# A change to a kernel

A Trainium2 kernel in raw Bass. Each change is traced through the code before it is run; then its result is given, and at the end why.

## The inputs

From the reference program:

~~~python
kernel_name = 'mk_sandwich_d2_jaxref_r8_966fe1'
~~~

The reference program's inputs, by name, type and shape:

~~~text
L0_attn_hidden_states: float32 [2, 512, 512]
L0_attn_W_in: float32 [2048, 512]
L0_attn_conv_w: float32 [1024, 4]
L0_attn_conv_b: float32 [1024]
L0_attn_W_x: float32 [64, 1024]
L0_attn_W_dt: float32 [1024, 32]
L0_attn_b_dt: float32 [1024]
L0_attn_A_log: float32 [1024, 16]
L0_attn_D: float32 [1024]
L0_attn_W_out: float32 [512, 1024]
L0_ffn_gate_qweight: int32 [64, 1376]
L0_ffn_gate_scales: float16 [4, 1376]
L0_ffn_gate_zeros: int32 [4, 172]
L0_ffn_up_qweight: int32 [64, 1376]
L0_ffn_up_scales: float16 [4, 1376]
L0_ffn_up_zeros: int32 [4, 172]
L0_ffn_down_qweight: int32 [172, 512]
L0_ffn_down_scales: float16 [11, 512]
L0_ffn_down_zeros: int32 [11, 64]
L1_attn_Wq: float32 [512, 16, 32]
L1_attn_bq: float32 [16, 32]
L1_attn_Wk: float32 [512, 16, 1]
L1_attn_bk: float32 [16, 1]
L1_attn_Wv: float32 [512, 16, 1]
L1_attn_bv: float32 [16, 1]
L1_ffn_gate_w: float32 [512, 8]
L1_ffn_up_w: float32 [512, 1024]
L1_ffn_down_w: float32 [1024, 512]
L1_ffn_fc1_w: float32 [512, 256]
L1_ffn_fc2_w: float32 [256, 512]
L1_ffn_expert_w: float32 [256, 256]
L1_ffn_ln_gamma: float32 [512]
L1_ffn_ln_beta: float32 [512]
~~~

## The kernel

This version passes the check below. Parts that the changes do not touch are left out, as marked.

~~~python
import numpy as np
import concourse.bass as bass
from concourse import mybir
from contextlib import ExitStack
T = 256
NCH = 4
HALO = 4
FT = 11
FW = [128] * 10 + [96]
def sandwich_program(nc, d, out, scr_b, scr_gu, scr_dn):
    F32 = mybir.dt.float32
    F16 = mybir.dt.float16
    I32 = mybir.dt.int32
    ALU = mybir.AluOpType
    ACT = mybir.ActivationFunctionType
    AX = mybir.AxisListType
    mult, add, sub = ALU.mult, ALU.add, ALU.subtract
    ctx = ExitStack()
    with ctx:
        def flat(deps):
            for x in deps:
                if x is None:
                    continue
                if isinstance(x, (list, tuple)):
                    yield from flat(x)
                else:
                    yield x
        program = []
        stream = ["pre"]
        class Instruction:
            def __init__(self, engine, sem, step, deps, ns, call, wait_ns):
                self.engine, self.sem, self.step = engine, sem, step
                self.deps = list(flat(deps))
                self.ns, self.call, self.wait_ns = ns, call, wait_ns
                self.stream = stream[0]
                self.value = None
                self.end = None
                program.append(self)
        def width(ap):
            n = 1
            for x in ap.shape[1:]:
                n *= x
            return n
        class Engine:
            def __init__(self, eng, name, price):
                self.eng = eng
                self.sem = Counter(name) if name else None
                self.price = price
                self.free_at = 0.0
                self.seen = {}
            def __call__(self, deps, fn, *a, **k):
                def call():
                    return fn(*a, **k)
                return Instruction(self, self.sem, 1, deps, self.price(fn.__name__, a, k), call, 0)
        class Counter:
            def __init__(self, name):
                self.handle = ctx.enter_context(nc.semaphore(name))
                self.n = 0
        def pe_price(fn, a, k):
            n = width(a[-1] if fn == "matmul" else a[0])
            return max(1.67 * n, 213) if fn == "matmul" else 108
        def act_price(fn, a, k):
            return 200 + 0.84 * width(a[0])
        def dve_price(fn, a, k):
            return 90 + 1.04 * width(a[1] if fn in ("bn_stats", "tensor_reduce") else a[0])
        def pool_price(fn, a, k):
            return 140 + (165 if ALU.pow in a else 2.1) * width(a[0])
        pe = Engine(nc.tensor, "s_pe", pe_price)
        act = Engine(nc.scalar, "s_act", act_price)
        dve = Engine(nc.vector, "s_dve", dve_price)
        pool = Engine(nc.gpsimd, "s_pool", pool_price)
        sp = Engine(nc.sync, None, None)
        class DmaSem:
            def __init__(self, name):
                self.sem = Counter(name)
            def start(self, q, deps, o, i):
                def call():
                    return q.eng.dma_start(o, i)
                return Instruction(q, self.sem, 16, deps, 60, call, 2000 + width(o) * 2.5)
        def emit(i):
            want = {}
            for p in i.deps:
                if p.value > want.get(p.sem, 0):
                    want[p.sem] = p.value
            for sem, value in want.items():
                if i.engine.seen.get(sem, 0) < value:
                    i.engine.eng.wait_ge(sem.handle, value)
                    i.engine.seen[sem] = value
            i.call().then_inc(i.sem.handle, i.step)
            i.sem.n += i.step
            i.value = i.sem.n
        def emit_all(rank):
            queues = {}
            for i in program:
                queues.setdefault((i.engine, i.stream), []).append(i)
            at = dict.fromkeys(queues, 0)
            left = len(program)
            while left:
                best = None
                for key, q in queues.items():
                    if at[key] == len(q):
                        continue
                    i = q[at[key]]
                    if any(p.end is None for p in i.deps):
                        continue
                    start = max([i.engine.free_at] + [p.end + 60 for p in i.deps])
                    order = (start, rank[i.stream])
                    if best is None or order < best[0]:
                        best = (order, key, i)
                (start, _), key, i = best
                i.engine.free_at = start + i.ns
                i.end = start + i.ns + i.wait_ns
                emit(i)
                at[key] += 1
                left -= 1
        AR = ctx.enter_context(nc.sbuf_tensor("arena", [128, 52736], F32))
        top = [0]
        def alloc(n):
            o = top[0]
            top[0] += n
            assert top[0] <= 52736, top[0]
            return AR[:, o:o + n]
        def v3(ap, a):
            return ap.rearrange("p (a b) -> p a b", a=a)
        def bc(ap, n):
            s = list(ap.shape)
            return ap.unsqueeze(len(s)).broadcast_to(s + [n])
        class Slot:
            def __init__(self, ap):
                self.ap = ap
                self.free = []
                self.held = False
            def put(self, *readers):
                self.free = list(readers)
                self.held = False
        class Ring:
            def __init__(self, aps):
                self.slots = [Slot(a) for a in aps]
                self.i = 0
            def take(self):
                for _ in self.slots:
                    s = self.slots[self.i % len(self.slots)]
                    self.i += 1
                    if not s.held:
                        s.held = True
                        return s
                raise RuntimeError("every slot is held")
        ident = alloc(128)
# ... lines 149 to 172 left out
        small_top = [0]
        def small(n):
            o = small_top[0]
            small_top[0] += n
            assert small_top[0] <= 1400
            return smalls[:, o:o + n]
        X1 = [v3(alloc(2048), 8) for _ in range(2)]
        SG = [v3(alloc(2048), 8) for _ in range(2)]
        scan_base = top[0]
        DT = [v3(alloc(1024), 4) for _ in range(2)]
        XP = [v3(alloc(1024), 4) for _ in range(2)]
        BR = [alloc(256) for _ in range(4)]
        HT = [alloc(256) for _ in range(8)]
        DBU = [v3(alloc(512), 2) for _ in range(4)]
        ACC = v3(alloc(1024), 2)
        TMP = [alloc(512) for _ in range(2)]
        XTP = v3(alloc(4 * (T + HALO)), 4)
        XIN = v3(alloc(1024), 2)
        WA = alloc(8 * 512)
        scan_end = top[0]
        banks = [ctx.enter_context(nc.psum_tensor(f"bank{i}", [128, 512], F32))[:, :] for i in range(8)]
        A_ring = Ring(banks[0:2])
        H_ring = Ring(banks[2:4])
        GA = Ring(banks[4:6])
        tmp_ring = Ring(TMP)
        dbu_ring = Ring(DBU)
        h_ring = Ring(HT)
        class Place:
            def __init__(self, name, take, banks):
                self.X = v3(take(1024), 2)
                self.XT = v3(take(1024), 4)
                self.IN = v3(take(2816), 11)
                self.A16 = v3(take(512).bitcast(F16), 2)
                self.Z = v3(take(1024), 2)
                self.XN = Ring([take(512) for _ in range(2)])
                self.TMP = Ring([take(512) for _ in range(2)])
                self.GU = [v3(take(1024), 8) for _ in range(4)]
                self.WR = [take(512) for _ in range(8)]
                self.G = Ring(banks)
                self.s_gu = [DmaSem(f"s_{name}gu{i}") for i in range(4)]
                self.s_wr = [DmaSem(f"s_{name}wr{i}") for i in range(8)]
                self.s_x = [DmaSem(f"s_{name}x{i}") for i in range(2)]
                self.s_out = [DmaSem(f"s_{name}out{i}") for i in range(2)]
                self.gu_read = []
                self.wr_read = []
                self.x_tok = [[], []]
                self.x_free = [[], []]
                self.xt_free = []
                self.in_free = []
                self.z_free = []
        post_base = top[0]
        PA = Place("a", alloc, banks[6:8])
        later = [scan_base]
        def take_later(n):
            later[0] += n
            assert later[0] <= scan_end
            return AR[:, later[0] - n:later[0]]
        PB = Place("b", take_later, banks[0:4])
        s_x0 = [DmaSem(f"s_xin{i}") for i in range(2)]
        xin_free = []
        def load_x(c):
            return [s_x0[i].start(sp, [xin_free], XIN[:, i, :], d["x"][(c * 2 + i) * 128:(c * 2 + i + 1) * 128, :])
                    for i in range(2)]
        s_wa = [DmaSem(f"s_wa{i}") for i in range(8)]
        wa_read = []
        def wa_block(src, a):
            i = len(wa_read)
            w = v3(WA[:, i % 8 * 512:i % 8 * 512 + 512], a)
            s = stream[0]
            stream[0] = "load"
            tok = s_wa[i % 8].start(sp, [wa_read[i - 8]] if i >= 8 else [], w, src)
            stream[0] = s
            return w, tok
        xin = {0: load_x(0)}
        tok_id = DmaSem("s_ident").start(sp, [], ident, d["ident"])
        consts = []
        for ap, name in ((cw, "conv_w"), (cb, "conv_b"), (WxT, "W_x"), (WdtT[:32], "W_dt"),
                         (bdt, "b_dt"), (Dv, "D"), (Alog, "A_log")):
            consts.append(DmaSem("s_" + name).start(sp, [], ap, d[name]))
        t_half = dve([], nc.vector.memset, mhalf, -0.5)
        t_cw = [dve([consts], nc.vector.tensor_scalar, cwh, cw, 0.5, 1.0, mult, mult),
# ... lines 254 to 256 left out
        t_a = dve([t], nc.vector.tensor_scalar, Aneg, Alog, -1.0, 1.0, mult, mult)
        def ln_stats(srcs, deps, half=False):
            n = len(srcs)
            st = v3(small(6 * n), n)
            mv = v3(small(2 * n), n)
            toks = []
            for i, s in enumerate(srcs):
                a = dve([deps[i]], nc.vector.bn_stats, st[:, i, :], s)
                toks.append(dve([a], nc.vector.bn_aggr, mv[:, i, :], st[:, i, :]))
            if half:
                m16 = small(2 * n).bitcast(F16)[:, 0:2 * n].rearrange("p (a b) -> p a b", a=n)
                a = dve([toks], nc.vector.tensor_copy, m16, mv)
                toks = [dve([a], nc.vector.tensor_copy, mv, m16)]
            ve = small(n)
            rs = small(n)
            a = pool([toks], nc.gpsimd.tensor_scalar, ve, mv[:, :, 1], 1e-5, 1.0, add, mult)
            b = pool([a, t_half], nc.gpsimd.tensor_tensor, rs, ve, mhalf[:, 0:n], ALU.pow)
            return mv[:, :, 0], rs, [toks, b]
        x1_free = [[], []]
        x1_tok = [None, None]
        sg_tok = [None, None]
        cn_tok = [None, None]
        sn_tok = [None, None]
        bscr_tok = [None, None]
        cn_free = [[], []]
        sn_free = [[], []]
        bscr_free = [[], []]
        xtp = {"free": [], "halo": None}
        s_bst = [DmaSem("s_bst0"), DmaSem("s_bst1")]
        def pre(c):
            p = c % 2
            xs = [XIN[:, i, :] for i in range(2)]
            mean, rs, lt = ln_stats(xs, xin[c])
            xn = []
            for i in range(2):
                xn.append(dve([lt], nc.vector.tensor_scalar, xs[i], xs[i], mean[:, i:i + 1], rs[:, i:i + 1], sub, mult))
            if c % 2 == 0:
                h = dve([xtp["free"]], nc.vector.memset, XTP[:, :, 0:HALO], 0.0)
            else:
                h = dve([xtp["free"], xtp["halo"]], nc.vector.tensor_copy, XTP[:, :, 0:HALO], halo)
            ev = [h]
            for i in range(2):
                g = GA.take()
                for k in range(4):
                    t = pe([xn[i], tok_id, g.free], nc.tensor.transpose,
                           g.ap[:, k * 128:(k + 1) * 128], xs[i][:, k * 128:(k + 1) * 128], ident)
                e = act([t, xtp["free"]], nc.scalar.copy,
                        XTP[:, :, HALO + i * 128:HALO + (i + 1) * 128], v3(g.ap, 4))
                g.put(e)
                ev.append(e)
            xin_free[:] = [t]
            if c + 1 < NCH:
                xin[c + 1] = load_x(c + 1)
            hs = dve([ev], nc.vector.tensor_copy, halo, XTP[:, :, T:T + HALO])
            xtp["halo"] = hs
            x1 = X1[p]
            toks = []
            for m in range(8):
                w, wt = wa_block(d["W_in"][m], 4)
                g = GA.take()
                for k in range(4):
                    t = pe([wt, ev, g.free], nc.tensor.matmul, g.ap[:, 0:T + HALO], w[:, k, :], XTP[:, k, :],
                           start=k == 0, stop=k == 3)
                wa_read.append(t)
                a = act([t, x1_free[p], t_cw], nc.scalar.activation, x1[:, m, :], g.ap[:, HALO:HALO + T],
                        ACT.Identity, scale=cwh[:, m, 3:4], bias=cbh[:, m:m + 1])
                for lag in (1, 2, 3):
                    a = dve([a], nc.vector.scalar_tensor_tensor, x1[:, m, :], g.ap[:, HALO - lag:HALO - lag + T],
                            cwh[:, m, 3 - lag:4 - lag], x1[:, m, :], mult, add)
                g.put(a)
                tm = tmp_ring.take()
                b = act([a, tm.free], nc.scalar.activation, tm.ap[:, 0:T], x1[:, m, :], ACT.Tanh)
                b = dve([b], nc.vector.scalar_tensor_tensor, x1[:, m, :], tm.ap[:, 0:T], 1.0, x1[:, m, :], add, mult)
                tm.put(b)
                toks.append(b)
            x1_tok[p] = toks
            g = GA.take()
            for tb in range(2):
                for m in range(8):
                    t = pe([toks[m], g.free, consts], nc.tensor.matmul, g.ap[:, tb * 64:(tb + 1) * 64],
                           x1[:, m, tb * 128:(tb + 1) * 128], WxT[:, m, :], start=m == 0, stop=m == 7)
            tm = tmp_ring.take()
# ... lines 339 to 387 left out
        dt_free = [[], []]
        xp_tok = [None, None]
        dtt_tok = [None, None]
        def dt_part(c, h):
            p = c % 2
            D_, X_ = DT[h], XP[h]
            ta, tb_ = [], []
            for j in range(4):
                m = h * 4 + j
                g = GA.take()
                t = pe([sn_tok[p], g.free, consts], nc.tensor.matmul, g.ap[:, 0:T], WdtT[0:32, m * 128:(m + 1) * 128],
                       snT2[p][0:32, :], start=True, stop=True)
                a = dve([t, dt_free[h]], nc.vector.tensor_scalar, D_[:, j, :], g.ap[:, 0:T], bdt[:, m:m + 1], 60.0, add, ALU.min)
                b = act([a], nc.scalar.activation, X_[:, j, :], g.ap[:, 0:T], ACT.Identity, bias=bdt[:, m:m + 1])
                g.put(b)
                ta.append(a)
                tb_.append(b)
            if h == 1:
                sn_free[p] = [t, bscr_tok[p]]
            e = act([ta], nc.scalar.activation, D_, D_, ACT.Exp)
            e = act([e], nc.scalar.activation, D_, D_, ACT.Ln, bias=1.0)
            f = dve([e, tb_], nc.vector.tensor_tensor, D_, D_, X_, ALU.max)
            dtt_tok[h] = f
            xp_tok[h] = dve([f, x1_tok[p]], nc.vector.tensor_tensor, X_, D_, X1[p][:, h * 4:h * 4 + 4, :], mult)
        s_br = [DmaSem(f"s_br{i}") for i in range(4)]
        acc_tok = {"free": [], 0: None, 1: None}
        br_read = []
        carry_tok = {}
        y_tok = [[], []]
        def load_b(c, n):
            i = len(br_read)
            t = s_br[i % 4].start(sp, [br_read[i - 4]] + [bscr_tok[c % 2]] if i >= 4 else [bscr_tok[c % 2]], BR[i % 4],
                                  scr_b[c % 2][n:n + 1, :].broadcast_to([128, T]))
            bscr_free[c % 2] = bscr_free[c % 2][-3:] + [t]
            return BR[i % 4], t
        def fold(c, h, n, hs):
            p = c % 2
            for tb in range(2):
                b = H_ring.take()
                for j in range(4):
                    t = pe([hs[j][1], b.free], nc.tensor.transpose, b.ap[:, j * 128:(j + 1) * 128],
                           hs[j][0].ap[:, tb * 128:(tb + 1) * 128], ident)
                    if tb == 1:
                        hs[j][0].put(t, hs[j][2])
                if n == 0:
                    r = dve([t, acc_tok["free"], cn_tok[p]], nc.vector.tensor_scalar, ACC[:, tb, :], b.ap,
                            cn2[p][:, tb, n:n + 1], 1.0, mult, mult)
                else:
                    r = dve([t, acc_tok[tb]], nc.vector.scalar_tensor_tensor, ACC[:, tb, :], b.ap,
                            cn2[p][:, tb, n:n + 1], ACC[:, tb, :], mult, add)
                acc_tok[tb] = r
                b.put(r)
                cn_free[p] = [r]
        def scan(c, h):
            p = c % 2
            prev = None
            for n in range(16):
                bn, bt = load_b(c, n)
                hs = []
                for j in range(4):
# ... lines 448 to 488 left out
            y_tok[p] = [y] if h == 0 else y_tok[p] + [y]
        def space(base, end):
            at = [base]
            def take(n):
                at[0] += n
                assert at[0] <= end
                return AR[:, at[0] - n:at[0]]
            return take
        gu_tok = {}
# ... lines 498 to 531 left out
            def affine(buf, r, col, dep):
                f = buf[0:r].bitcast(I32)
                return dve([dep, zt], nc.vector.tensor_scalar, buf[0:r], f, z1[0:r, col:col + 1], sc[0:r, col:col + 1], sub, mult)
# ... lines 535 to 587 left out
        def late_weights():
            take = space(post_base, top[0])
            wq = take(2048)
            bq = take(512)
            ET = v3(take(512), 2)
            fc2 = v3(take(1024), 2)
            ql = []
            for n, (o_, i_) in enumerate((
# ... lines 596 to 599 left out
                    (beta, d["beta"].broadcast_to([128, 512])), (fc1, d["fc1"]), (ET, d["ET"]), (fc2, d["fc2"]))):
                ql.append(DmaSem(f"s_late{n}").start(sp, [], o_, i_))
            a = dve([ql], nc.vector.tensor_reduce, W48[:, :, 0:16], wq.rearrange("p (k a b) -> p k a b", k=4, a=16), AX.X, add)
            b = dve([ql], nc.vector.tensor_reduce, b48[:, 0:16], v3(bq, 16), AX.X, add)
            a = dve([a], nc.vector.tensor_scalar, W48[:, :, 0:16], W48[:, :, 0:16], 0.25, 1.0, mult, mult)
            b = dve([b], nc.vector.tensor_scalar, b48[:, 0:16], b48[:, 0:16], 0.25, 1.0, mult, mult)
            for l in range(2):
                g = PA.G.take()
                for m in range(2):
                    t = pe([ql, g.free], nc.tensor.matmul, g.ap, ET[:, m, l * 128:(l + 1) * 128], fc2[:, m, :], start=m == 0, stop=m == 1)
                e = act([t], nc.scalar.copy, Gm[:, l, :], g.ap)
                g.put(e)
            late.extend([ql, a, b, e])
            late_done.extend([t, a, b])
        def in_load_stream(f, *a):
            s = stream[0]
            stream[0] = "load"
            r = f(*a)
            stream[0] = s
            return r
        def wout(c, P, fresh):
            p = c % 2
            for i in range(2):
                r = (2 * c + i) * 128
                P.x_tok[i] = [in_load_stream(P.s_x[i].start, sp, [P.x_free[i], fresh], P.X[:, i, :], d["x"][r:r + 128, :])]
            gs = [GA.take() for _ in range(2)]
            for m in range(8):
                w, wt = wa_block(d["W_out"][m], 1)
                toks = []
                for i in range(2):
                    toks.append(pe([y_tok[p], wt, gs[i].free], nc.tensor.matmul, gs[i].ap, X1[p][:, m, i * 128:(i + 1) * 128],
                                   w[:, 0, :], start=m == 0, stop=m == 7))
                wa_read.append(toks[1])
            x1_free[p] = [toks[1], y_tok[p]]
            mean, rs, lt = ln_stats([g.ap for g in gs], toks)
            for i in range(2):
                b = P.XN.take()
                a = dve([lt, b.free, fresh], nc.vector.tensor_scalar, b.ap, gs[i].ap, mean[:, i:i + 1], rs[:, i:i + 1], sub, mult)
                gs[i].put(a)
                a = pool([a, P.x_tok[i]], nc.gpsimd.tensor_tensor, P.X[:, i, :], P.X[:, i, :], b.ap, add)
                b.put(a)
                P.x_tok[i] = [a]
        def norm_t(P, fresh=()):
            mean, rs, lt = ln_stats([P.X[:, i, :] for i in range(2)], P.x_tok)
            ev = []
            for i in range(2):
                b = P.XN.take()
                a = dve([lt, b.free], nc.vector.tensor_scalar, b.ap, P.X[:, i, :], mean[:, i:i + 1], rs[:, i:i + 1], sub, mult)
                P.x_free[i] = [a]
                g = P.G.take()
                for k in range(4):
                    tt = pe([a, g.free], nc.tensor.transpose, g.ap[:, k * 128:(k + 1) * 128], b.ap[:, k * 128:(k + 1) * 128], ident)
                b.put(tt)
                e = act([tt, P.xt_free, list(fresh)], nc.scalar.copy, P.XT[:, :, i * 128:(i + 1) * 128], v3(g.ap, 4))
                g.put(e)
                ev.append(e)
            return ev
        def gu_block(P, m, fresh):
            i = len(P.gu_read)
            t = in_load_stream(P.s_gu[i % 4].start, sp, [fresh, gu_tok[m], P.gu_read[i - 4] if i >= 4 else None],
                               P.GU[i % 4][:, :, 0:FW[m]], scr_gu[m].rearrange("p a k n -> p (a k) n")[:, :, 0:FW[m]])
            return P.GU[i % 4], t
        def wr_block(P, src, a, deps):
            i = len(P.wr_read)
            w = v3(P.WR[i % 8], a)
            t = in_load_stream(P.s_wr[i % 8].start, sp, [deps, P.wr_read[i - 8] if i >= 8 else None], w[0:src.shape[0]], src)
            return w, t
        def post(c, P, fresh):
            ev = norm_t(P, fresh)
            it = []
            for m in range(FT):
                r = FW[m]
                w, wt = gu_block(P, m, fresh)
                g = P.G.take()
                for a in range(2):
                    for k in range(4):
                        t = pe([ev, wt, g.free], nc.tensor.matmul, g.ap[0:r, a * 256:a * 256 + 256], w[:, a * 4 + k, 0:r],
                               P.XT[:, k, :], start=k == 0, stop=k == 3)
                P.gu_read.append(t)
                tm = P.TMP.take()
                tv = tm.ap[0:r, 0:256]
                a = act([t, tm.free], nc.scalar.activation, tv, g.ap[0:r, 0:256], ACT.Tanh, scale=0.5)
                a = dve([a], nc.vector.scalar_tensor_tensor, tv, tv, 1.0, g.ap[0:r, 0:256], add, mult)
                a = dve([a, P.in_free, fresh], nc.vector.scalar_tensor_tensor, P.IN[0:r, m, :], tv, 0.5,
                        g.ap[0:r, 256:512], mult, mult)
                g.put(a)
                tm.put(a)
                it.append(a)
            P.xt_free = [t]
            gs = [P.G.take(), P.G.take()]
            for m in range(FT):
                r = FW[m]
                w, wt = wr_block(P, scr_dn[m][0:r, :].unsqueeze(1), 1, [fresh, dn_tok[m]])
                toks = []
                for i in range(2):
                    toks.append(pe([it[m], wt, gs[i].free], nc.tensor.matmul, gs[i].ap, P.IN[0:r, m, i * 128:(i + 1) * 128],
                                   w[0:r, 0, :], start=m == 0, stop=m == FT - 1))
                P.wr_read.append(toks[1])
            P.in_free = toks
            ht = []
            for i in range(2):
                e = act([toks[i]], nc.scalar.copy, P.A16[:, i, :], gs[i].ap)
                gs[i].put(e)
                ht.append(e)
            mean, rs, lt = ln_stats([P.A16[:, i, :] for i in range(2)], ht, half=True)
            for i in range(2):
                a = dve([lt], nc.vector.tensor_scalar, P.A16[:, i, :], P.A16[:, i, :], mean[:, i:i + 1], rs[:, i:i + 1], sub, mult)
                a = dve([a, P.x_free[i]], nc.vector.tensor_tensor, P.X[:, i, :], P.X[:, i, :], P.A16[:, i, :], add)
                P.x_tok[i] = [a]
            ev = norm_t(P)
            g = P.G.take()
            for i in range(2):
                for k in range(4):
                    t = pe([ev, late, g.free], nc.tensor.matmul, g.ap[:, i * 48:(i + 1) * 48], P.XT[:, k, i * 128:(i + 1) * 128],
                           W48[:, k, :], start=k == 0, stop=k == 3)
            P.xt_free = [t]
            tm = P.TMP.take()
            qkv = v3(tm.ap[:, 0:96], 2)
            a = dve([t, tm.free], nc.vector.tensor_tensor, qkv, v3(g.ap[:, 0:96], 2), b48.unsqueeze(1).broadcast_to([128, 2, 48]), add)
            g.put(a)
            S = P.Z.rearrange("p a b -> p (a b)")[:, 0:512].rearrange("p (t d e) -> p t d e", t=2, d=16)
            sa = []
            for i in range(2):
                sa.append(dve([a, P.z_free], nc.vector.tensor_tensor, S[:, i], bc(qkv[:, i, 0:16], 16),
                              qkv[:, i, 16:32].unsqueeze(1).broadcast_to([128, 16, 16]), mult))
            mx = tm.ap[:, 96:128]
            den = tm.ap[:, 128:160]
            num = tm.ap[:, 160:192]
            Sf = S.rearrange("p t d e -> p (t d) e")
            b = dve([sa], nc.vector.tensor_reduce, mx, Sf, AX.X, ALU.max)
            b = dve([b], nc.vector.tensor_tensor, Sf, Sf, bc(mx, 16), sub)
            b = act([b], nc.scalar.activation, Sf, Sf, ACT.Exp)
            dn = dve([b], nc.vector.tensor_reduce, den, Sf, AX.X, add)
            rc = dve([dn], nc.vector.reciprocal, den, den)
            vs = []
            for i in range(2):
                vs.append(dve([dn], nc.vector.tensor_tensor, S[:, i], S[:, i],
                              qkv[:, i, 32:48].unsqueeze(1).broadcast_to([128, 16, 16]), mult))
            b = dve([vs], nc.vector.tensor_reduce, num, Sf, AX.X, add)
            P.z_free = [b]
            b = dve([b, rc], nc.vector.tensor_tensor, num, num, den, mult)
            n3 = v3(num, 2)
            mean, rs, lt = ln_stats([n3[:, i, :] for i in range(2)], [b, b])
            for i in range(2):
                a = dve([lt], nc.vector.tensor_scalar, n3[:, i, :], n3[:, i, :], mean[:, i:i + 1], rs[:, i:i + 1], sub, mult)
                x3 = v3(P.X[:, i, :], 16)
                a = dve([a, P.x_free[i]], nc.vector.tensor_tensor, x3, x3, bc(n3[:, i, :], 32), add)
                P.x_tok[i] = [a]
            tm.put(a)
            ev = norm_t(P)
            g = P.G.take()
            for i in range(2):
                for k in range(4):
                    t = pe([ev, g.free], nc.tensor.matmul, g.ap[:, i * 8:(i + 1) * 8], P.XT[:, k, i * 128:(i + 1) * 128],
                           gw[:, k, :], start=k == 0, stop=k == 3)
            top8 = v3(small(16), 2)
            rr = small(2)
            mt = []
            for i in range(2):
                mt.append(dve([t], nc.vector.max, top8[:, i, :], g.ap[:, i * 8:(i + 1) * 8]))
            g.put(*mt)
            rt = dve([mt], nc.vector.tensor_tensor, rr, top8[:, :, 0], top8[:, :, 1], add)
            xl = []
            for i in range(2):
                g = P.G.take()
                for k in range(4):
                    t = pe([ev, g.free], nc.tensor.matmul, g.ap[:, 0:256], P.XT[:, k, i * 128:(i + 1) * 128], fc1[:, k, :],
                           start=k == 0, stop=k == 3)
                b = P.XN.take()
                e = act([t, rt, b.free], nc.scalar.activation, b.ap[:, 0:256], g.ap[:, 0:256], ACT.Copy, scale=rr[:, i:i + 1])
                g.put(e)
                g = P.G.take()
                for l in range(2):
                    t = pe([e, g.free], nc.tensor.transpose, g.ap[:, l * 128:(l + 1) * 128], b.ap[:, l * 128:(l + 1) * 128], ident)
                b.put(t)
                e = act([t, P.in_free], nc.scalar.copy, P.IN[:, 8:10, i * 128:(i + 1) * 128], v3(g.ap[:, 0:256], 2))
# ... lines 776 to 790 left out
            P.xt_free = [t]
            gs = [P.G.take(), P.G.take()]
            for m in range(8):
                w, wt = wr_block(P, d["down_w"][m], 1, [])
                for i in range(2):
                    t = pe([it[m], wt, gs[i].free], nc.tensor.matmul, gs[i].ap, P.IN[:, m, i * 128:(i + 1) * 128], w[:, 0, :],
                           start=m == 0, stop=False)
                P.wr_read.append(t)
            toks = []
            for i in range(2):
                for l in range(2):
                    t = pe([xl], nc.tensor.matmul, gs[i].ap, P.IN[:, 8 + l, i * 128:(i + 1) * 128], Gm[:, l, :], start=False, stop=l == 1)
                toks.append(t)
            P.in_free = toks
            mean, rs, lt = ln_stats([g.ap for g in gs], toks)
            zt = []
            for i in range(2):
                z = P.Z[:, i, :]
                a = dve([lt, P.z_free], nc.vector.tensor_scalar, z, gs[i].ap, mean[:, i:i + 1], rs[:, i:i + 1], sub, mult)
                gs[i].put(a)
                a = pool([a], nc.gpsimd.tensor_tensor, z, z, gamma, mult)
                zt.append(pool([a], nc.gpsimd.tensor_tensor, z, z, beta, add))
            mean, rs, lt = ln_stats([P.Z[:, i, :] for i in range(2)], zt)
            zf = []
            for i in range(2):
                z = P.Z[:, i, :]
                a = dve([lt], nc.vector.tensor_scalar, z, z, mean[:, i:i + 1], rs[:, i:i + 1], sub, mult)
                a = pool([a, P.x_free[i]], nc.gpsimd.tensor_tensor, P.X[:, i, :], P.X[:, i, :], z, add)
                zf.append(a)
                r = (2 * c + i) * 128
                P.x_free[i] = [P.s_out[i].start(sp, [a], out[r:r + 128, :], P.X[:, i, :])]
            P.z_free = zf
        rank = {"scan": 0, "pre": 1, "dt": 2, "load": 3, "post": 4, "post3": 5, "side": 6}
        def part(name, f, *a):
            stream[0] = name
            f(*a)
        part("pre", pre, 0)
        part("dt", dt_part, 0, 1)
        part("side", dequant)
        part("side", late_weights)
        fresh = [deq_done, late_done]
        for c in range(NCH):
            part("scan", scan, c, 0)
            if c + 1 < NCH:
                part("pre", pre, c + 1)
                part("dt", dt_part, c + 1, 0)
            part("scan", scan, c, 1)
            if c + 1 < NCH:
                part("dt", dt_part, c + 1, 1)
            if c < NCH - 1:
                part("post", wout, c, PA, fresh)
                part("post", post, c, PA, fresh)
        over = [acc_tok["free"], y_tok[1], br_read[-4:], dt_free, h_ring.slots[0].free]
        over = [over, [s.free for r in (h_ring, dbu_ring, tmp_ring, A_ring, H_ring) for s in r.slots]]
        part("post3", wout, NCH - 1, PB, over)
        over.append(wa_read[-8:])
        part("post3", post, NCH - 1, PB, over)
        emit_all(rank)
        for s in PA.s_out + PB.s_out + s_gst + s_bst:
            nc.sync.wait_ge(s.sem.handle, s.sem.n)
def kernel(**a):
    import concourse.bacc as bacc
    from concourse.bass_utils import run_bass_kernel_spmd
    g = {k: np.asarray(v) for k, v in a.items()}
    C = np.ascontiguousarray
    def cols(v):
        return C(v.reshape((8, 128) + v.shape[1:]).swapaxes(0, 1))
    def ktile(w):
        return C(w.reshape(w.shape[0] // 128, 128, w.shape[1]).swapaxes(0, 1))
    P = "L0_attn_"
    inp = {
        "x": C(g[P + "hidden_states"].reshape(1024, 512)),
        "ident": np.eye(128, dtype=np.float32),
        "W_in": C(g[P + "W_in"].reshape(16, 128, 4, 128).transpose(0, 3, 2, 1)),
        "conv_w": cols(g[P + "conv_w"]), "conv_b": cols(g[P + "conv_b"]),
# ... lines 866 to 870 left out
    P = "L0_ffn_"
    def both(f):
        return [f(g[P + n]) for n in ("gate_" + f.key, "up_" + f.key)]
    def pair(key, f):
        x = [f(g[P + n + key]) for n in ("gate_", "up_")]
        x = np.stack(x, 1)
        j = x.shape[2]
        return (C(x[:1280].reshape(10, 128, 2, j).transpose(1, 0, 2, 3)).reshape(128, 20, j), C(x[1280:]))
# ... lines 879 to 881 left out
    def down(v):
        return C(v.reshape(4, 128, -1).swapaxes(0, 1))
# ... lines 884 to 887 left out
    P = "L1_attn_"
# ... lines 889 to 894 left out
    P = "L1_ffn_"
# ... lines 896 to 904 left out
    d = {n: nc.dram_tensor(f"in_{n}", v.shape, mybir.dt.from_np(v.dtype), kind="ExternalInput").ap()
         for n, v in inp.items()}
    out = nc.dram_tensor("out_0_dram", [1024, 512], mybir.dt.float32, kind="ExternalOutput").ap()
    f32 = mybir.dt.float32
    scr_b = nc.dram_tensor("scr_b", [2, 16, T], f32, kind="Internal").ap()
    scr_gu = nc.dram_tensor("scr_gu", [FT, 128, 2, 4, 128], f32, kind="Internal").ap()
    scr_dn = nc.dram_tensor("scr_dn", [FT, 128, 512], f32, kind="Internal").ap()
# ... lines 912 to 915 left out
~~~

## The check

Each version is built for the chip and then run in the instruction-level simulator with its race detector on. The run must end, and the outputs must be finite and agree with the reference within bounds. A version can fail by a data race, a semaphore race, a deadlock, NaN or inf, wrong values, a read of memory that it has not written, or a refusal by the build. The simulator fills memory that was never written with NaN and refuses most reads of bytes that still belong to an earlier tile.

## Change 1, to the kernel above

~~~diff
--- before.py
+++ after.py
@@ -187,7 +187,6 @@
         ACC = v3(alloc(1024), 2)
         TMP = [alloc(512) for _ in range(2)]
         XTP = v3(alloc(4 * (T + HALO)), 4)
-        XIN = v3(alloc(1024), 2)
         WA = alloc(8 * 512)
         scan_end = top[0]
         banks = [ctx.enter_context(nc.psum_tensor(f"bank{i}", [128, 512], F32))[:, :] for i in range(8)]
@@ -199,7 +198,6 @@
         h_ring = Ring(HT)
         class Place:
             def __init__(self, name, take, banks):
-                self.X = v3(take(1024), 2)
                 self.XT = v3(take(1024), 4)
                 self.IN = v3(take(2816), 11)
                 self.A16 = v3(take(512).bitcast(F16), 2)
@@ -211,15 +209,14 @@
                 self.G = Ring(banks)
                 self.s_gu = [DmaSem(f"s_{name}gu{i}") for i in range(4)]
                 self.s_wr = [DmaSem(f"s_{name}wr{i}") for i in range(8)]
-                self.s_x = [DmaSem(f"s_{name}x{i}") for i in range(2)]
                 self.s_out = [DmaSem(f"s_{name}out{i}") for i in range(2)]
                 self.gu_read = []
                 self.wr_read = []
-                self.x_tok = [[], []]
                 self.x_free = [[], []]
                 self.xt_free = []
                 self.in_free = []
                 self.z_free = []
+        XC = [v3(alloc(1024), 2) for _ in range(NCH)]
         post_base = top[0]
         PA = Place("a", alloc, banks[6:8])
         later = [scan_base]
@@ -228,11 +225,11 @@
             assert later[0] <= scan_end
             return AR[:, later[0] - n:later[0]]
         PB = Place("b", take_later, banks[0:4])
-        s_x0 = [DmaSem(f"s_xin{i}") for i in range(2)]
-        xin_free = []
+        x_tok = {}
         def load_x(c):
-            return [s_x0[i].start(sp, [xin_free], XIN[:, i, :], d["x"][(c * 2 + i) * 128:(c * 2 + i + 1) * 128, :])
-                    for i in range(2)]
+            for i in range(2):
+                r = (2 * c + i) * 128
+                x_tok[c, i] = DmaSem(f"s_x{c}{i}").start(sp, [], XC[c][:, i, :], d["x"][r:r + 128, :])
         s_wa = [DmaSem(f"s_wa{i}") for i in range(8)]
         wa_read = []
         def wa_block(src, a):
@@ -243,7 +240,7 @@
             tok = s_wa[i % 8].start(sp, [wa_read[i - 8]] if i >= 8 else [], w, src)
             stream[0] = s
             return w, tok
-        xin = {0: load_x(0)}
+        load_x(0)
         tok_id = DmaSem("s_ident").start(sp, [], ident, d["ident"])
         consts = []
         for ap, name in ((cw, "conv_w"), (cb, "conv_b"), (WxT, "W_x"), (WdtT[:32], "W_dt"),
@@ -285,28 +282,26 @@
         s_bst = [DmaSem("s_bst0"), DmaSem("s_bst1")]
         def pre(c):
             p = c % 2
-            xs = [XIN[:, i, :] for i in range(2)]
-            mean, rs, lt = ln_stats(xs, xin[c])
-            xn = []
-            for i in range(2):
-                xn.append(dve([lt], nc.vector.tensor_scalar, xs[i], xs[i], mean[:, i:i + 1], rs[:, i:i + 1], sub, mult))
+            mean, rs, lt = ln_stats([XC[c][:, i, :] for i in range(2)], [x_tok[c, 0], x_tok[c, 1]])
             if c % 2 == 0:
                 h = dve([xtp["free"]], nc.vector.memset, XTP[:, :, 0:HALO], 0.0)
             else:
                 h = dve([xtp["free"], xtp["halo"]], nc.vector.tensor_copy, XTP[:, :, 0:HALO], halo)
             ev = [h]
             for i in range(2):
+                tm = tmp_ring.take()
+                a = dve([lt, tm.free], nc.vector.tensor_scalar, tm.ap, XC[c][:, i, :], mean[:, i:i + 1], rs[:, i:i + 1], sub, mult)
                 g = GA.take()
                 for k in range(4):
-                    t = pe([xn[i], tok_id, g.free], nc.tensor.transpose,
-                           g.ap[:, k * 128:(k + 1) * 128], xs[i][:, k * 128:(k + 1) * 128], ident)
+                    t = pe([a, tok_id, g.free], nc.tensor.transpose,
+                           g.ap[:, k * 128:(k + 1) * 128], tm.ap[:, k * 128:(k + 1) * 128], ident)
+                tm.put(t)
                 e = act([t, xtp["free"]], nc.scalar.copy,
                         XTP[:, :, HALO + i * 128:HALO + (i + 1) * 128], v3(g.ap, 4))
                 g.put(e)
                 ev.append(e)
-            xin_free[:] = [t]
             if c + 1 < NCH:
-                xin[c + 1] = load_x(c + 1)
+                load_x(c + 1)
             hs = dve([ev], nc.vector.tensor_copy, halo, XTP[:, :, T:T + HALO])
             xtp["halo"] = hs
             x1 = X1[p]
@@ -617,11 +612,8 @@
             r = f(*a)
             stream[0] = s
             return r
-        def wout(c, P, fresh):
+        def wout(c):
             p = c % 2
-            for i in range(2):
-                r = (2 * c + i) * 128
-                P.x_tok[i] = [in_load_stream(P.s_x[i].start, sp, [P.x_free[i], fresh], P.X[:, i, :], d["x"][r:r + 128, :])]
             gs = [GA.take() for _ in range(2)]
             for m in range(8):
                 w, wt = wa_block(d["W_out"][m], 1)
@@ -633,18 +625,18 @@
             x1_free[p] = [toks[1], y_tok[p]]
             mean, rs, lt = ln_stats([g.ap for g in gs], toks)
             for i in range(2):
+                b = tmp_ring.take()
+                a = dve([lt, b.free], nc.vector.tensor_scalar, b.ap, gs[i].ap, mean[:, i:i + 1], rs[:, i:i + 1], sub, mult)
+                gs[i].put(a)
+                a = pool([a, x_tok[c, i]], nc.gpsimd.tensor_tensor, XC[c][:, i, :], XC[c][:, i, :], b.ap, add)
+                b.put(a)
+                x_tok[c, i] = a
+        def norm_t(c, P, fresh=()):
+            mean, rs, lt = ln_stats([XC[c][:, i, :] for i in range(2)], [x_tok[c, i] for i in range(2)])
+            ev = []
+            for i in range(2):
                 b = P.XN.take()
-                a = dve([lt, b.free, fresh], nc.vector.tensor_scalar, b.ap, gs[i].ap, mean[:, i:i + 1], rs[:, i:i + 1], sub, mult)
-                gs[i].put(a)
-                a = pool([a, P.x_tok[i]], nc.gpsimd.tensor_tensor, P.X[:, i, :], P.X[:, i, :], b.ap, add)
-                b.put(a)
-                P.x_tok[i] = [a]
-        def norm_t(P, fresh=()):
-            mean, rs, lt = ln_stats([P.X[:, i, :] for i in range(2)], P.x_tok)
-            ev = []
-            for i in range(2):
-                b = P.XN.take()
-                a = dve([lt, b.free], nc.vector.tensor_scalar, b.ap, P.X[:, i, :], mean[:, i:i + 1], rs[:, i:i + 1], sub, mult)
+                a = dve([lt, b.free], nc.vector.tensor_scalar, b.ap, XC[c][:, i, :], mean[:, i:i + 1], rs[:, i:i + 1], sub, mult)
                 P.x_free[i] = [a]
                 g = P.G.take()
                 for k in range(4):
@@ -665,7 +657,7 @@
             t = in_load_stream(P.s_wr[i % 8].start, sp, [deps, P.wr_read[i - 8] if i >= 8 else None], w[0:src.shape[0]], src)
             return w, t
         def post(c, P, fresh):
-            ev = norm_t(P, fresh)
+            ev = norm_t(c, P, fresh)
             it = []
             for m in range(FT):
                 r = FW[m]
@@ -704,9 +696,9 @@
             mean, rs, lt = ln_stats([P.A16[:, i, :] for i in range(2)], ht, half=True)
             for i in range(2):
                 a = dve([lt], nc.vector.tensor_scalar, P.A16[:, i, :], P.A16[:, i, :], mean[:, i:i + 1], rs[:, i:i + 1], sub, mult)
-                a = dve([a, P.x_free[i]], nc.vector.tensor_tensor, P.X[:, i, :], P.X[:, i, :], P.A16[:, i, :], add)
-                P.x_tok[i] = [a]
-            ev = norm_t(P)
+                a = dve([a, P.x_free[i]], nc.vector.tensor_tensor, XC[c][:, i, :], XC[c][:, i, :], P.A16[:, i, :], add)
+                x_tok[c, i] = a
+            ev = norm_t(c, P)
             g = P.G.take()
             for i in range(2):
                 for k in range(4):
@@ -742,11 +734,11 @@
             mean, rs, lt = ln_stats([n3[:, i, :] for i in range(2)], [b, b])
             for i in range(2):
                 a = dve([lt], nc.vector.tensor_scalar, n3[:, i, :], n3[:, i, :], mean[:, i:i + 1], rs[:, i:i + 1], sub, mult)
-                x3 = v3(P.X[:, i, :], 16)
+                x3 = v3(XC[c][:, i, :], 16)
                 a = dve([a, P.x_free[i]], nc.vector.tensor_tensor, x3, x3, bc(n3[:, i, :], 32), add)
-                P.x_tok[i] = [a]
+                x_tok[c, i] = a
             tm.put(a)
-            ev = norm_t(P)
+            ev = norm_t(c, P)
             g = P.G.take()
             for i in range(2):
                 for k in range(4):
@@ -815,12 +807,12 @@
             for i in range(2):
                 z = P.Z[:, i, :]
                 a = dve([lt], nc.vector.tensor_scalar, z, z, mean[:, i:i + 1], rs[:, i:i + 1], sub, mult)
-                a = pool([a, P.x_free[i]], nc.gpsimd.tensor_tensor, P.X[:, i, :], P.X[:, i, :], z, add)
+                a = pool([a, P.x_free[i]], nc.gpsimd.tensor_tensor, XC[c][:, i, :], XC[c][:, i, :], z, add)
                 zf.append(a)
                 r = (2 * c + i) * 128
-                P.x_free[i] = [P.s_out[i].start(sp, [a], out[r:r + 128, :], P.X[:, i, :])]
+                P.x_free[i] = [P.s_out[i].start(sp, [a], out[r:r + 128, :], XC[c][:, i, :])]
             P.z_free = zf
-        rank = {"scan": 0, "pre": 1, "dt": 2, "load": 3, "post": 4, "post3": 5, "side": 6}
+        rank = {"scan": 0, "pre": 1, "dt": 2, "wout": 2, "load": 3, "post": 4, "post3": 5, "side": 6}
         def part(name, f, *a):
             stream[0] = name
             f(*a)
@@ -838,11 +830,11 @@
             if c + 1 < NCH:
                 part("dt", dt_part, c + 1, 1)
             if c < NCH - 1:
-                part("post", wout, c, PA, fresh)
+                part("wout", wout, c)
                 part("post", post, c, PA, fresh)
         over = [acc_tok["free"], y_tok[1], br_read[-4:], dt_free, h_ring.slots[0].free]
         over = [over, [s.free for r in (h_ring, dbu_ring, tmp_ring, A_ring, H_ring) for s in r.slots]]
-        part("post3", wout, NCH - 1, PB, over)
+        part("wout", wout, NCH - 1)
         over.append(wa_read[-8:])
         part("post3", post, NCH - 1, PB, over)
         emit_all(rank)
~~~

### Trace

1. Hunks in order.
 - XIN (1024 words) leaves the scan region. `self.X`, `s_x` and `x_tok` leave Place.
 - XC, 4 x 1024 words, is allocated just before `post_base`.
 - `load_x(c)` fills XC[c] with one semaphore per (c, i), and `xin_free` goes.
 - `pre` normalises into `tmp_ring` slots instead of in place.
 - `wout(c)` loses P and `fresh`, drops the second load of x, and uses `tmp_ring` instead of P.XN.
 - `norm_t` and `post` use XC[c] and `x_tok[c, i]`.
 - A stream "wout" of rank 2 is added, and chunk 3 uses it in place of "post3".

2. Space. The arena grows by 4096 - 1024 - 1024 = 2048 words. The printed allocations come to 128 + 8192 + 16400 + 4096 + 15616 = 44432 of 52736, and lines 149 to 172 add an unprinted amount, so the full total cannot be formed. PB needs XT 1024 + IN 2816 + A16 512 + Z 1024 + XN 1024 + TMP 1024 + GU 4096 + WR 4096 = 15616. The scan region is now 16400, so its assert holds. `late_weights` takes 4096 from `post_base`, which lies after XC, so XC is not under it. The space that `dequant` takes is partly left out.

3. Is XC[c] written before it is read? `load_x(0)` runs ahead of `pre(0)`. `load_x(c + 1)` runs inside `pre(c)` for c = 0, 1, 2, so all four chunks are loaded. In `pre(c)`, bn_stats of tile i waits on `x_tok[c, i]`. Each chunk has its own bytes, so no load needs a reader's token. The semaphores are one per load and reach only 16. That place closes.

4. Can the Pool add in `wout(c)` overwrite XC[c] while `pre(c)` reads it? The add waits on the DVE `a` of `wout`. That follows the matmuls, `y_tok`, the scan and `x1_tok`, hence the transposes of the tiles normalised in `pre(c)`. The reads ended long before. In `post`, the bn_stats waits on the Pool token through `x_tok[c, i]`, and later in-place adds wait on `P.x_free[i]`. For PA from c to c+1 that list also holds the earlier store's token, which costs time only.

5. Can the new `tmp_ring` uses hold each other for ever? In `pre`, a slot is taken, written with `tm.free`, and put with the last transpose before the next take. In `wout`, the slot is put with the Pool add. Each dependency is created earlier in the program, and each stream keeps program order, so `emit_all` always has a ready instruction. No "every slot is held" arises from the printed takes; those within `scan` are partly left out. Between streams, the next writer waits on the last reader, so slot reuse inside the ring is ordered.

6. Operands: `tm.ap` is 512 words of SBUF. The DVE reads XC or PSUM and writes it, PE transposes it to GA, and Pool reads only SBUF. These are legal.

7. Do the ring's bytes have any other owner? PB is carved from `scan_base`. Offsets in words from there:
 - Scan side: DT 0, XP 2048, BR 4096, HT 5120, DBU 7168, ACC 9216, TMP[0] 10240 to 10752, TMP[1] 10752 to 11264, XTP 11264 to 12304, WA 12304 to 16400.
 - PB side: XT 0, IN 1024, A16 3840, Z 4352, XN 5376, TMP 6400, GU[0] 7424, GU[1] 8448, GU[2] 9472 to 10496, GU[3] 10496 to 11520, WR 11520 to 15616.
 GU[2] therefore covers words 10240 to 10495 of TMP[0]. GU[3] covers the rest of TMP[0] and all of TMP[1].

8. Which waits guard GU[2] and GU[3] in `post(3, PB)`? `gu_block` starts the DMA with `[fresh, gu_tok[m], ...None]` for i = 2 and 3. `fresh` is `over`. `over` takes `s.free for r in (... tmp_ring ...)` before `part("wout", wout, NCH - 1)` is called. `put` executes `self.free = list(readers)`, a new list, so the snapshot keeps the old tokens. After `wout(3)` only `over.append(wa_read[-8:])` is added, and these are the eight PE tokens `toks[1]`, m = 0 to 7.

9. What does `wout(3)` do after those tokens? It takes two slots of a two-slot ring, so both TMP[0] and TMP[1]. After the m = 7 matmuls it runs bn_stats and bn_aggr on two banks, then two Pool instructions. Only then does the DVE write `b.ap`, followed by the Pool add that reads it. All of that lies after the last PE token. The DMAs into GU[2] and GU[3] wait for that PE token but for neither this DVE write nor this Pool read.

10. Does something else on SP order them? The loads share stream "load". The W_out loads of `wout(3)` sit behind the loads of `post(2)` and just before the GU loads of `post(3)`. So waits from `post(2)` loads are met before the m = 7 matmul and say nothing about the later LayerNorm. The `gu_tok` values come from the dequant part, long before. A store of `post(2)` might precede on SP, but its Pool token need not come after `wout(3)`'s add. `P.gu_read` has no entry for the first four loads. Nothing printed closes it.

11. Earlier form compared: `wout` wrote PB.XN, a PB buffer at fixed bytes disjoint from PB.GU, and used no scan TMP after the snapshot. The snapshot was then complete for TMP. The move of these tiles opened the hole.

12. How do the two meet in time? The first DMAs into GU[2] and GU[3] each move 1024 words per partition and become eligible at the m = 7 matmul. The DVE and Pool accesses come within a few microseconds after it, inside the DMA's flight. The Trainium skill on DMA states that only the full completion semaphore orders a DMA's data. No such wait stands on the DVE write or the Pool read.

13. Among the remaining places, PB.XT, IN, Z and XN overlay DT, XP, BR and HT, whose last users are in the snapshot. WR overlays XTP and WA; the WA reads are in `wa_read[-8:]`. The GA banks 4 and 5 used by `wout(3)` are disjoint from PB's banks 0 to 3.

14. Weighing: the unordered pair on TMP[0]/GU[2] and TMP[0:2]/GU[3] follows from printed lines and is missing on every schedule. Wrong gate/up weights or wrong normalised rows could follow, but the race detector should meet the unordered access first. A space refusal rests on hidden lines and is less likely. The forecast is a data race in the last chunk.

Verdict before the run: it fails with a data race (chance of passing: 4 in 100).

### Result

The version failed with a data race.

~~~text
RaceCondition: Single-core race (core 0)
WRITE(arena) without proper synchronization with prior op WRITE(arena) that updates s_bgu2 to 16, but this WRITE only waited on s_bgu2 >= 0. The prior op is SDMA packets on HWDGE queue of SP (qSPDynamicHW) engines 0,1,2,3,4,5,6,7,8,9,10,11,12,13,14,15 (#419 on engine 0).
Prior Instruction I-9904 :  SP DMACopy out=[dt.float32@arena_set+25164:[[52736, 128], [1, 1024]]] in=[dt.float32@scr_gu_set+262144:[[1024, 128], [1, 1024]]] queue=qSPDynamicHW mode=Copy oob_is_err=True cce_op=AluOpType.bypass single_packet=False ant_dge_precooked=True  update:S[s_bgu2]+=16
Current Instruction I-9916 : DVE TensorScalarPtr wait:S[s_pool]>=356 out=[dt.float32@arena_set+25932:[[52736, 128], [1, 512]]] in=[dt.float32@bank4_set:[[512, 128], [1, 512]], dt.float32@arena_set+6818:[[52736, 128], [2, 1]], dt.float32@arena_set+6824:[[52736, 128], [1, 1]]] op0=AluOpType.subtract reverse0=False op1=AluOpType.mult reverse1=False apply_transpose=False is_tensor_scalar_addr=False is_scalar_tensor_tensor=False is_tensor_tensor_scan=False negate_second_output=False  update:S[s_dve]++1
~~~

## Trying a fix

Steps 7 to 9 found it: I-9904 fills GU[2] on `s_bgu2`; I-9916, `wout(3)`'s DVE write of TMP[0] at 25932, follows unordered. `over` must be taken after `wout(3)`. `norm_t` also writes XN without the `fresh` wait that `wout` used to supply; the patch adds it.

~~~diff
--- before.py
+++ after.py
@@ -637,5 +637,5 @@
             for i in range(2):
                 b = P.XN.take()
-                a = dve([lt, b.free], nc.vector.tensor_scalar, b.ap, XC[c][:, i, :], mean[:, i:i + 1], rs[:, i:i + 1], sub, mult)
+                a = dve([lt, b.free, list(fresh)], nc.vector.tensor_scalar, b.ap, XC[c][:, i, :], mean[:, i:i + 1], rs[:, i:i + 1], sub, mult)
                 P.x_free[i] = [a]
                 g = P.G.take()
@@ -833,7 +833,7 @@
                 part("wout", wout, c)
                 part("post", post, c, PA, fresh)
+        part("wout", wout, NCH - 1)
         over = [acc_tok["free"], y_tok[1], br_read[-4:], dt_free, h_ring.slots[0].free]
         over = [over, [s.free for r in (h_ring, dbu_ring, tmp_ring, A_ring, H_ring) for s in r.slots]]
-        part("wout", wout, NCH - 1)
         over.append(wa_read[-8:])
         part("post3", post, NCH - 1, PB, over)
~~~

The snapshot now holds both Pool adds of `wout(3)`, and each follows its DVE write, so the loads into GU[2] and GU[3] come after both accesses. The first XN writes, and the transposes into PB's banks behind them, now wait on `fresh` too. Every added dependency is created earlier in the program, so no deadlock should arise, and no space changes. What remains is a second overlap resting on left-out lines of `scan` or `dequant`, which is less likely. Chance of passing: 87 in 100.

The patched version passed the check.

The pass confirms the later snapshot: the loads into `GU[2]` and `GU[3]` now wait for both Pool adds of `wout(3)`. It was not run on a chip. The patch cures the fault and keeps the whole change, but gives up the overlap of the first `GU[0]` and `GU[1]` loads with that LayerNorm. The `norm_t` wait was not tested alone.

## Why change 1 failed

A buffer laid over another may be filled only after the last access to the old bytes, and a list of tokens covers the uses made before it was taken. That follows from `self.free = list(readers)` and the message; the Trainium skill's page on DMA adds that the full completion semaphore alone shows landed data.

Before the change, `wout` wrote `PB.XN`, disjoint from `PB.GU`.

A chip is exposed too (not run): a late DVE write destroys gate/up weights, and a late DMA can destroy the normalised tile before Pool reads it.

The trace in hindsight. The cause was the right one. Steps 7 to 9 decided it, and recounted they hold.

Step 4 is false in "that list also holds the earlier store's token": `norm_t` executes `P.x_free[i] = [a]` before `post` first reads the list.

Step 13 counts on the snapshot for `PB.XN`, but the first write there, in `norm_t`, did not wait on `fresh` itself; the patched version adds that wait.

The result settles the doubt in step 10: nothing ordered the DMA with the write. The `GU[3]` overlap is the same fault, unnamed by the message, and the patched version guards it by the same snapshot. Steps 2, 5, 13 and 14 rested partly on left-out lines.

To carry over. When a stage moves its scratch into a ring whose bytes a later buffer overlays, check that the list of tokens guarding the overlay is taken after that stage's last `put`, or has that stage's last tokens added to it, and lay both buffers out in words.
